# A change to a kernel

A Trainium2 kernel in raw Bass for eight cores. Each change is traced through the code before it is run; then its result is given, and at the end why.

## The inputs

From the reference program:

~~~python
kernel_name = 'mk_seq_preln_d1_jaxref_4096_63f434'
def setup_inputs(seed: int = 0):
    np.random.seed(seed)
    _w = jnp.asarray
    def _L0_attn_setup():
        import jax, jax.numpy as jnp
        import numpy as np
        HIDDEN = 4096
        NHQ = 32
        NHKV = 8
        HEAD_DIM = HIDDEN // NHQ
        THETA = 10000.0
        def _rope(x, theta_base):
            b, h, s, d = x.shape
            inv_freq = 1.0 / theta_base ** (jnp.arange(0, d, 2, dtype=jnp.float32)[:d // 2] / d)
            freqs = jnp.arange(s, dtype=jnp.float32)[:, None] * inv_freq[None, :]
            cos = jnp.cos(freqs).astype(x.dtype)
            sin = jnp.sin(freqs).astype(x.dtype)
            x1, x2 = (x[..., :d // 2], x[..., d // 2:])
            return jnp.concatenate([x1 * cos - x2 * sin, x2 * cos + x1 * sin], axis=-1)
        key = jax.random.key(seed)
        ks = jax.random.split(key, 5)
        std = 1.0 / np.sqrt(HIDDEN)
        x = jax.random.normal(ks[0], (2, 2048, HIDDEN), dtype=jnp.float32)
        Wq = jax.random.normal(ks[1], (HIDDEN, HIDDEN), dtype=jnp.float32) * std
        Wk = jax.random.normal(ks[2], (HIDDEN, NHKV * HEAD_DIM), dtype=jnp.float32) * std
        Wv = jax.random.normal(ks[3], (HIDDEN, NHKV * HEAD_DIM), dtype=jnp.float32) * std
        Wo = jax.random.normal(ks[4], (HIDDEN, HIDDEN), dtype=jnp.float32) * std
        return {'x': x, 'Wq': Wq, 'Wk': Wk, 'Wv': Wv, 'Wo': Wo}
    _L0_attn_in = _L0_attn_setup()
    def _L0_ffn_setup():
        import jax, jax.numpy as jnp
        import numpy as np
        LORA_R = 16
        SCALE = 16.0 / np.sqrt(16.0)
        NUM_EXPERTS = 4
        TOP_K = 2
        IN_F = 4096
        OUT_F = 4096
        key = jax.random.key(seed)
        k_x, k_a, k_b, k_r = jax.random.split(key, 4)
        x = jax.random.normal(k_x, (2, 2048, IN_F), dtype=jnp.float32)
        A = jax.random.normal(k_a, (NUM_EXPERTS, LORA_R, IN_F), dtype=jnp.float32) * (1.0 / np.sqrt(IN_F))
        B = jax.random.normal(k_b, (NUM_EXPERTS, OUT_F, LORA_R), dtype=jnp.float32) * 0.02
        Wr = jax.random.normal(k_r, (NUM_EXPERTS, IN_F), dtype=jnp.float32) * 0.02
        return {'x': x, 'A': A, 'B': B, 'Wr': Wr}
    _L0_ffn_in = _L0_ffn_setup()
    _d = {
        "L0_attn_x": _L0_attn_in["x"],
        "L0_attn_Wq": _L0_attn_in["Wq"],
        "L0_attn_Wk": _L0_attn_in["Wk"],
        "L0_attn_Wv": _L0_attn_in["Wv"],
        "L0_attn_Wo": _L0_attn_in["Wo"],
        "L0_ffn_A": _L0_ffn_in["A"],
        "L0_ffn_B": _L0_ffn_in["B"],
        "L0_ffn_Wr": _L0_ffn_in["Wr"],
    }
    _x0 = _d["L0_attn_x"]
    _d["L0_attn_x"] = jax.random.normal(jax.random.fold_in(jax.random.key(seed), 1), (8, 2048, 4096), dtype=_x0.dtype)
    del _x0
    return _d
~~~

## The kernel

This version passes the check below. Parts that the changes do not touch are left out, as marked.

~~~python
import numpy as np
import ml_dtypes
import concourse.bass as bass
import concourse.mybir as mybir
from concourse.bass_utils import run_bass_kernel_spmd
BFNP = ml_dtypes.bfloat16
F32 = mybir.dt.float32
F32R = mybir.dt.float32r
BF16 = mybir.dt.bfloat16
AX = mybir.AxisListType.X
OP = mybir.AluOpType
AF = mybir.ActivationFunctionType
NEG_SHIFT = -16.0
EPS = 1e-5
D = 4096
S = 2048
NCH = D // 128
NKV = 8
NG = 4
NT = S // 128
NE = 4
R = 16
ER = NE * R
EW = ER + NE + 1
SCL = float(1.0 / np.sqrt(128.0))
GQ = (1, 2, 3, 0)
TILES = tuple(4 * g + jl for g in range(NG) for jl in (3, 2, 1, 0))
STEPS = [(tp, j, i) for tp, j in enumerate(TILES) for i in range(j + 1)]
NSTEP = len(STEPS)
ENDS = [sum(j + 1 for j in TILES[:tp + 1]) - 1 for tp in range(NT)]
ONES_AT = {ENDS[tp] + 3: tp for tp in range(NT)}
OUT_AT = {ENDS[tp] + 5: tp for tp in range(NT)}
NTICK = NSTEP + 5
def stage_units(k):
    q = [(k, "Q", h, g) for h in range(4) for g in GQ]
    if k == 0:
        return [(k, c, 0, g) for g in range(NG) for c in "KV"] + q
    return q + [(k, c, 0, g) for c in "KV" for g in range(NG)]
UNITS = [u for k in range(NKV) for u in stage_units(k)]
NU = len(UNITS)
UNIT_NO = {u: n for n, u in enumerate(UNITS)}
ROPED = [u for u in UNITS if u[1] != "V"]
ROPE_NO = {u: n for n, u in enumerate(ROPED)}
HEADS = []
# ... lines 45 to 47 left out
HEAD_NO = {hd: n for n, hd in enumerate(HEADS)}
FIRST_UNIT = {hd: min(n for n, u in enumerate(UNITS) if u[:3] == hd) for hd in HEADS}
FINAL_UNIT = {hd: max(n for n, u in enumerate(UNITS) if u[:3] == hd) for hd in HEADS}
NBLK = 4 * len(HEADS)
def ropes_ready(k, g):
    need = [(k, "K", 0, gg) for gg in range(g + 1)] + [(k, "Q", h, g) for h in range(4)]
    return max(ROPE_NO[u] for u in need) + 1
def adds_of(tp):
    return max(1, TILES[tp])
ADDS_THROUGH = [sum(adds_of(t) for t in range(tp + 1)) for tp in range(NT)]
ADDS_STAGE = ADDS_THROUGH[-1]
def adds_at(step):
    k, s = divmod(step, NSTEP)
    tp, j, i = STEPS[s]
    before = ADDS_THROUGH[tp] - adds_of(tp)
    return k * ADDS_STAGE + before + max(1, i)
def blk_slot(b):
    return b if b < 8 else (b - 8) % 7
def blk_fill(b):
    return sum(1 for x in range(b + 1) if blk_slot(x) == blk_slot(b))
def unit_ticks(n):
    k, pos = divmod(n, 24)
    if n < 24 or (n < NU and pos >= 16):
        return 0, 0, 0
    if n < NU:
        return k - 1, NTICK * pos // 16, NTICK * (pos + 1) // 16
    u = n - NU
    first = 0 if u == 0 else min(NTICK, 16 + 5 * (u - 1))
    return 7, first, min(NTICK, 16 + 5 * u)
def by_dve(n):
    return 2 + n % 2
def evacs_dve(n):
    return sum(by_dve(m) for m in range(n))
def evacs_act(n):
    return 4 * n - evacs_dve(n)
NH = 39
NW = 3
NOUT = 8
NPU = NG * 32
def deltas_in(u):
    g, j = divmod(u, 32)
    if g == 0 or j < 2 or j > 10:
        return range(0)
    a = 0 if j == 2 else 2 + 4 * (j - 3)
    return range((g - 1) * 32 + a, (g - 1) * 32 + min(32, 2 + 4 * (j - 2)))
def build_program():
    nc = bass.Bass("TRN2", target_bir_lowering=False)
    x_d = nc.dram_tensor("x", [S, D], F32, kind="ExternalInput").ap()
    xt_d = nc.dram_tensor("xt", [NG, 32, 128, 512], F32, kind="ExternalInput").ap()
    wqkv_d = nc.dram_tensor("wqkv", [NKV, 6, 128, D], F32, kind="ExternalInput").ap()
    wo_d = nc.dram_tensor("wo", [32, 128, D], F32, kind="ExternalInput").ap()
    awr_d = nc.dram_tensor("awr", [128, NCH * EW], F32, kind="ExternalInput").ap()
    bcat_d = nc.dram_tensor("bcat", [128, D // 2], F32, kind="ExternalInput").ap()
    cost_d = nc.dram_tensor("cost", [128, S], F32, kind="ExternalInput").ap()
    sint_d = nc.dram_tensor("sint", [128, S], F32, kind="ExternalInput").ap()
    iden_d = nc.dram_tensor("iden", [128, 128], BF16, kind="ExternalInput").ap()
    idenf_d = nc.dram_tensor("idenf", [EW, EW], F32, kind="ExternalInput").ap()
    tri_d = nc.dram_tensor("tri", [128, 128], BF16, kind="ExternalInput").ap()
    out_d = nc.dram_tensor("out", [NG, 32, 128, 512], F32, kind="ExternalOutput").ap()
    wos_d = nc.dram_tensor("wos", [32, 128, D], BF16, kind="Internal").ap()
    ao_d = nc.dram_tensor("aod", [NG, 128, 28 * 512], BF16, kind="Internal").ap()
    backing_h = nc.sbuf_tensor("backing", [128, 212800], mybir.dt.uint8).__enter__()
    base_addr = nc.lookup_mloc(backing_h).addr
    def at(name, cols, dtype, off):
        size = 2 if dtype == BF16 else 4
        assert off + cols * size <= 212800 and off % 4 == 0
        return nc.alloc_sbuf_tensor_at(name, [128, cols], dtype, offset=base_addr + off)
    XQ = 131072
    EO = XQ + 28672
    KO = EO + 4096
    TO = KO + 8192
    WR = TO + 16384
    ES = WR + 14336
    RC = ES + 4096
    TT = RC + 2048
    CO = TT + 2048
# ... lines 124 to 154 left out
    cvals = small[:, 12:16]
    onec = small[:, 16:17]
    aoT = [at("aoT0", 28 * 512, BF16, 0), at("aoT1", 28 * 512, BF16, 3 * 32768)]
    h_off = ([28672, 30720] + [32768 + 2048 * i for i in range(16)]
# ... lines 159 to 164 left out
    AQ = XQ + 4096
    awr = at("awr_sb", NCH * EW, BF16, AQ)
    shift = at("shift", 512, F32, AQ + 4416)
    ssq = at("ssq", 512, F32, AQ + 4416 + 2048)
    sq = at("sq", 512, F32, AQ + 4416 + 4096)
    dring = [at("d0", 512, BF16, AQ + 4416 + 6144), at("d1", 512, BF16, TT), at("d2", 512, BF16, TT + 1024)]
    csum = at("csum", EW, F32, AQ + 4416 + 7168)
    idenf = at("idenf_sb", EW, F32, AQ + 4416 + 7168 + 288)
    bcat = at("bcat_sb", D // 2, BF16, EO)
    midsb = at("midsb", 512, F32, KO)
    gcm = at("gcm", 272, F32, KO + 2048)
    gtmp = at("gtmp", 272, F32, KO + 3136)
    gmidT = at("gmidT", 512, BF16, KO + 4224)
    gmid = at("gmid", 256, BF16, KO + 5248)
    gsm = at("gsm", 128, F32, KO + 5760)
    bank = [nc.psum_tensor(f"bank{i}", [128, 512], F32).__enter__()[:, :] for i in range(8)]
    pbank, sbank, obank = bank[0:2], bank[2:4], bank[4:6]
    nbank, mbank = bank[6], bank[7]
    lnbank = [b.bitcast(BF16) for b in bank[2:6]]
    mbank_bf = mbank.bitcast(BF16)
    dbank = bank[2:6]
    def sem(name):
        return nc.semaphore(name).__enter__()
    s_iden, s_tri, s_cos, s_sin, s_idf = (sem("iden_in"), sem("tri_in"), sem("cos_in"),
                                          sem("sin_in"), sem("idenf_in"))
    s_awr, s_bcat = sem("awr_in"), sem("bcat_in")
    s_x = [sem(f"x{i}_in") for i in range(4)]
    s_w = [sem(f"w{i}_in") for i in range(8)]
# ... lines 193 to 196 left out
    s_xl = [sem(f"xt{i}_in") for i in range(NOUT)]
    s_out = [sem(f"out{i}_done") for i in range(NOUT)]
    s_cv, s_bn, s_ag, s_nm = sem("consts"), sem("bnstats"), sem("bnaggr"), sem("nmean_done")
    s_ln1, s_rs, s_xn = sem("lnvar"), sem("negmr_done"), sem("normed")
    s_tp, s_evd, s_eva = sem("tile_transposed"), sem("xnT_by_dve"), sem("xnT_by_act")
    s_prj, s_blk = sem("unit_done"), sem("block_used")
    s_rr, s_rope = sem("rope_products"), sem("rope_done")
    s_vT, s_vtp, s_ve = sem("vT_evac"), sem("v_transposed"), sem("v_evac")
    s_sc, s_ex, s_tri_v, s_pv, s_es = (sem("scores_done"), sem("exp_done"), sem("tri_done"),
                                       sem("pv_done"), sem("rowsum_add"))
    s_n, s_ln, s_rcp, s_ao = sem("rowsum_bcast"), sem("rowsum_ln"), sem("rowsum_rcp"), sem("ao_done")
    s_wo, s_h, s_hb = sem("wo_unit_done"), sem("resid_done"), sem("h0_cast")
    s_shm, s_sh, s_d = sem("shift_mm"), sem("shift_done"), sem("d_done")
    s_sq, s_ss = sem("square_done"), sem("square_sum")
    s_mid, s_me, s_st, s_cs, s_csd = (sem("mid_mm"), sem("mid_evac"), sem("token_stats"),
                                      sem("colsum_mm"), sem("colsum_evac"))
    s_gv, s_gr, s_gx, s_gt, s_gte = (sem("gate_ops"), sem("rstd2_done"), sem("gate_exp"),
                                     sem("gmidT_mm"), sem("gmidT_evac"))
    s_dl, s_la = sem("delta_mm"), sem("delta_add")
    def qhead(k, g, hh, p0=0, p1=128):
        return qslot[(k % 2, g)][p0:p1, hh * 512:(hh + 1) * 512]
    def qtile(k, g, jl):
        return qslot[(k % 2, g)][:, :].rearrange("p (h t) -> p h t", t=512)[
            :, :, jl * 128:(jl + 1) * 128]
    def heads4(ap):
        return ap.rearrange("p (h q) -> p h q", q=128)
    def xchunk(g, ci):
        return xnT[:, (g * NCH + ci) * 512:(g * NCH + ci + 1) * 512]
    def x_fill(n):
        return (n % 4, n // 4 + 1) if n < 12 else ((n - 12) % 2, 4 + (n - 12) // 2)
    GATE_OPS = 18
    def tensor_program(e):
        def tile_transposes(n, q):
            src = xsn[x_fill(n)[0]]
            e.wait_ge(s_xn, 2 * n + q // 2 + 1)
            if n and q < by_dve(n - 1):
                e.wait_ge(s_evd, evacs_dve(n - 1) + q + 1)
            elif n:
                e.wait_ge(s_eva, evacs_act(n - 1) + q - by_dve(n - 1) + 1)
            for c in range(8):
                m = nc.tensor.transpose(lnbank[q][:, c * 128:(c + 1) * 128],
                                        src[:, (q * 8 + c) * 128:(q * 8 + c + 1) * 128],
                                        iden[:, :])
            m.then_inc(s_tp, 1)
        def score(step):
            k, s = divmod(step, NSTEP)
            tp, j, i = STEPS[s]
            g, jl = divmod(j, 4)
            if tp % 4 == 0 and i == 0:
                e.wait_ge(s_rope, ropes_ready(k, g))
            if step >= 2:
                e.wait_ge(s_ex, step - 1)
            nc.tensor.matmul(heads4(sbank[step % 2]), kt[:, i * 128:(i + 1) * 128],
                             qtile(k, g, jl), start=True, stop=True).then_inc(s_sc, 1)
        def values(step):
            k, s = divmod(step, NSTEP)
# ... lines 253 to 256 left out
            if i == 0 and tp % 4 == 0:
                e.wait_ge(s_ve, k * 4 + j // 4 + 1)
            e.wait_ge(s_ex, step + 1)
            if i == j:
                e.wait_ge(s_tri_v, t + 1)
            nc.tensor.matmul(obank[t % 2], vt[:, i * 128:(i + 1) * 128], ering[step % 4][:, :],
                             start=(i == 0), stop=(i == j)).then_inc(s_pv, 1)
        def row_sums(t):
            k, tp = divmod(t, NT)
            e.wait_ge(s_es, k * ADDS_STAGE + ADDS_THROUGH[tp])
            if t:
                e.wait_ge(s_ln, t)
            nc.tensor.matmul(nbank, onesr[:, :], esum[t % 2][:, :],
                             start=True, stop=True).then_inc(s_n, 1)
        def tick(k, s):
            if s < NSTEP:
                score(k * NSTEP + s)
            if s in ONES_AT:
                row_sums(k * NT + ONES_AT[s])
            if 2 <= s < NSTEP + 2:
                values(k * NSTEP + s - 2)
        def v_transposes(n):
            k, c, hh, g = UNITS[n]
            nv = k * 4 + g
            e.wait_ge(s_vT, nv + 1)
            if nv:
                e.wait_ge(s_ve, nv)
            for a in range(4):
                m = nc.tensor.transpose(mbank_bf[:, a * 128:(a + 1) * 128],
                                        tb[nv % 2][:, a * 128:(a + 1) * 128], iden[:, :])
            m.then_inc(s_vtp, 1)
        def tick_slots(n, span):
            k, a, b = unit_ticks(n)
            at_mm = {}
            for x in range(a, b):
                at_mm.setdefault((2 * (x - a) + 1) * span // (2 * (b - a)), []).append(x)
            return k, at_mm
        def bank_free(n):
            if n < 2:
                return
            u = UNITS[n - 2]
            if u[1] == "V":
                e.wait_ge(s_vT, u[0] * 4 + u[3] + 1)
            else:
                e.wait_ge(s_rr, 3 * (ROPE_NO[u] + 1))
        def delta(d):
            g, j = divmod(d, 32)
            if d % 32 == 0:
                e.wait_ge(s_gte, g + 1)
            if d == 0:
                e.wait_ge(s_bcat, 16)
            if d >= 4:
                e.wait_ge(s_la, d - 3)
            p0 = 64 * (j % 2)
            nc.tensor.matmul(dbank[d % 4], bcat[p0:p0 + 64, (j // 2) * 128:(j // 2 + 1) * 128],
                             gmidT[p0:p0 + 64, :], start=True, stop=True).then_inc(s_dl, 1)
        def mid_product(u):
            g, j = divmod(u, 32)
            e.wait_ge(s_d, u + 1)
            if u == 0:
                e.wait_ge(s_awr, 16)
            nc.tensor.matmul(mbank[0:EW, :], awr[:, j * EW:(j + 1) * EW], dring[u % 3][:, :],
                             start=(j == 0), stop=(j == 31)).then_inc(s_mid, 1)
        def shift_product(g):
            e.wait_ge(s_hb, g + 1)
            if g == 0:
                e.wait_ge(s_ve, 4 * NKV)
            else:
                e.wait_ge(s_me, g)
            nc.tensor.matmul(mbank, onesb[:, :], dring[(g * 32) % 3][:, :],
                             start=True, stop=True).then_inc(s_shm, 1)
        def column_sums():
            e.wait_ge(s_ln, NKV * NT)
            for ci in range(NCH):
                m = nc.tensor.matmul(nbank[:, 0:EW], onesb[:, :], awr[:, ci * EW:(ci + 1) * EW],
                                     start=(ci == 0), stop=(ci == NCH - 1))
            m.then_inc(s_cs, 1)
        def token_stats(g):
            e.wait_ge(s_me, g + 1)
            e.wait_ge(s_ss, 31 * (g + 1))
            if g == 0:
                e.wait_ge(s_csd, 1)
                e.wait_ge(s_idf, 16)
            else:
                e.wait_ge(s_gv, GATE_OPS * g)
            for t in range(4):
                nc.tensor.transpose(nbank[:, t * EW:(t + 1) * EW],
                                    midsb[0:EW, t * 128:(t + 1) * 128], idenf[0:EW, 0:EW])
            for t in range(4):
                m = nc.tensor.matmul(nbank[:, 4 * EW + t:4 * EW + t + 1],
                                     ssq[:, t * 128:(t + 1) * 128], onec[:, 0:1],
                                     start=True, stop=True)
            m.then_inc(s_st, 1)
        def gmid_transposes(g):
            e.wait_ge(s_gv, GATE_OPS * (g + 1))
            if g == 0:
                e.wait_ge(s_ex, NKV * NSTEP)
            else:
                e.wait_ge(s_la, g * 32)
            for p0 in (0, 64):
                for t in range(4):
                    m = nc.tensor.matmul(dbank[3][p0:p0 + 64, t * 128:(t + 1) * 128],
                                         gmid[:, t * 64:(t + 1) * 64], iden[:, :],
                                         start=True, stop=True)
            m.then_inc(s_gt, 1)
        e.wait_ge(s_iden, 16)
# ... lines 363 to 390 left out
        for u in range(NPU):
# ... lines 392 to 401 left out
            for ci in range(NCH):
                if j == 0 and ci == 28:
                    e.wait_ge(s_ao, 7 * NT + 4 * (g + 1))
                src = aoT[g % 2][:, ci * 512:(ci + 1) * 512] if ci < 28 else qhead(7, g, ci - 28)
                m = nc.tensor.matmul(pbank[u % 2], wob[u % NW][:, ci * 128:(ci + 1) * 128], src,
                                     start=(ci == 0), stop=(ci == NCH - 1))
                if ci == NCH - 1:
                    m.then_inc(s_wo, 1)
                for s in at_mm.get(ci, ()):
                    tick(ka, s)
                if u == 0 and ci == 15:
                    v_transposes(NU - 1)
                if ci % 8 == 5 and len(dl) > (ci // 8 - (4 - len(dl))) >= 0:
                    delta(dl[ci // 8 - (4 - len(dl))])
                if ci == 6 and j == 1 and g:
                    token_stats(g - 1)
                if ci == 8 and j == 2:
                    mid_product(u - 2)
                if ci == 12 and j == 2 and g:
                    gmid_transposes(g - 1)
                if ci == 16 and j == 1:
                    shift_product(g)
                if ci == 24 and u and j != 1:
                    mid_product(u - 1)
            if u == 31:
                column_sums()
        mid_product(NPU - 1)
        token_stats(NG - 1)
        gmid_transposes(NG - 1)
        for d in range(96, 128):
            delta(d)
    def scalar_program(e):
        def normalise(n, between):
# ... lines 435 to 443 left out
            e.wait_ge(s_nm, n + 1)
            nc.scalar.activation(negmr[p], nmean[p], AF.Identity, scale=rstd[p]).then_inc(s_rs, 1)
            e.wait_ge(s_rs, n + 1)
            nc.scalar.activation(xsn[b][:, 0:2048], xs[b][:, 0:2048], AF.Identity,
# ... lines 448 to 452 left out
        def evac_xnT(n):
            g, jl = divmod(n, 4)
            for q in range(by_dve(n), 4):
                dst = xnT[:, (g * NCH + q * 8) * 512:(g * NCH + q * 8 + 8) * 512].rearrange(
                    "p (a t) -> p a t", t=512)[:, :, jl * 128:(jl + 1) * 128]
                e.wait_ge(s_tp, 4 * n + q + 1)
                nc.scalar.activation(dst, heads4(lnbank[q]), AF.Identity).then_inc(s_eva, 1)
        def evac_vT(n):
            k, c, hh, g = UNITS[n]
            nv = k * 4 + g
            e.wait_ge(s_prj, n + 1)
            if k == 0:
                e.wait_ge(s_rope, ROPE_NO[(0, "K", 0, g)] + 1)
            else:
                e.wait_ge(s_rope, ROPE_NO[(k, "K", 0, NG - 1)] + 1)
            if nv >= 2:
                e.wait_ge(s_vtp, nv - 1)
            nc.scalar.activation(tb[nv % 2][:, :], pbank[n % 2], AF.Identity).then_inc(s_vT, 1)
        def evac_v(n):
            k, c, hh, g = UNITS[n]
            nv = k * 4 + g
            e.wait_ge(s_vtp, nv + 1)
            if k:
                e.wait_ge(s_pv, k * NSTEP)
            nc.scalar.activation(vt[:, g * 512:(g + 1) * 512], mbank_bf[:, 0:512],
                                 AF.Identity).then_inc(s_ve, 1)
        def exponentials(step):
            e.wait_ge(s_sc, step + 1)
            if step >= 4:
                e.wait_ge(s_pv, step - 3)
                e.wait_ge(s_es, adds_at(step - 4))
            nc.scalar.activation(ering[step % 4][:, :], sbank[step % 2], AF.Exp,
                                 bias=cvals[:, 3:4], scale=cvals[:, 2:3]).then_inc(s_ex, 1)
        def inverse_sums(t):
            e.wait_ge(s_n, t + 1)
            if t:
                e.wait_ge(s_ao, t)
            nc.scalar.activation(rcp[:, :], nbank, AF.Ln).then_inc(s_ln, 1)
            e.wait_ge(s_ln, t + 1)
            nc.scalar.activation(rcp[:, :], rcp[:, :], AF.Exp, scale=-1.0).then_inc(s_rcp, 1)
        def tick(k, s):
            if s < NSTEP:
                exponentials(k * NSTEP + s)
            if s in ONES_AT:
                inverse_sums(k * NT + ONES_AT[s])
        def square(u):
            g, j = divmod(u, 32)
            e.wait_ge(s_d, u + 1)
            if j == 0:
                if g:
                    e.wait_ge(s_st, g)
                else:
                    e.wait_ge(s_aod[1], 16 * 7)
                nc.scalar.activation(ssq[:, :], dring[u % 3][:, :], AF.Square).then_inc(s_sq, 1)
                return
            if 31 * g + j - 1 >= 1:
                e.wait_ge(s_ss, 31 * g + j - 1)
            nc.scalar.activation(sq[:, :], dring[u % 3][:, :], AF.Square).then_inc(s_sq, 1)
        def evac_mid(g):
            e.wait_ge(s_mid, 32 * (g + 1))
            if g:
                e.wait_ge(s_st, g)
            nc.scalar.activation(midsb[0:EW, :], mbank[0:EW, :], AF.Identity).then_inc(s_me, 1)
        def gate_rows(g):
            e.wait_ge(s_gv, GATE_OPS * g + 4)
            nc.scalar.activation(gsm[:, 16:20], gsm[:, 12:16], AF.Ln,
                                 bias=cvals[:, 0:1]).then_inc(s_gr, 1)
            e.wait_ge(s_gr, 2 * g + 1)
            nc.scalar.activation(gsm[:, 20:24], gsm[:, 16:20], AF.Exp,
                                 scale=cvals[:, 1:2]).then_inc(s_gr, 1)
            e.wait_ge(s_gv, GATE_OPS * g + 13)
            nc.scalar.activation(gsm[:, 64:80], gsm[:, 48:64], AF.Exp).then_inc(s_gx, 1)
        def evac_gmidT(g):
            e.wait_ge(s_gt, g + 1)
            if g:
                e.wait_ge(s_dl, 32 * g)
            nc.scalar.activation(gmidT[:, :], dbank[3], AF.Identity).then_inc(s_gte, 1)
        e.wait_ge(s_cv, 8)
        for n in range(NT):
            def between(n=n):
                if n:
                    evac_xnT(n - 1)
# ... lines 535 to 572 left out
            if g and j == 2:
                evac_gmidT(g - 1)
        square(NPU - 1)
        evac_mid(NG - 1)
        gate_rows(NG - 1)
        evac_gmidT(NG - 1)
    def vector_program(e):
        def stats(n):
            p = n % 2
            b, fill = x_fill(n)
            e.wait_ge(s_x[b], 16 * fill)
            if n:
                e.wait_ge(s_ag, n)
            for su in range(8):
                nc.vector.bn_stats(bst[:, 6 * su:6 * (su + 1)],
                                   xs[b][:, 512 * su:512 * (su + 1)]).then_inc(s_bn, 1)
            e.wait_ge(s_bn, 8 * (n + 1))
            if n >= 2:
                e.wait_ge(s_rs, n - 1)
            nc.vector.bn_aggr(agg[p], bst[:, :]).then_inc(s_ag, 1)
            e.wait_ge(s_ag, n + 1)
            nc.vector.tensor_scalar(nmean[p], agg[p][:, 0:1], -1.0, 0.0,
                                    OP.mult, OP.add).then_inc(s_nm, 1)
        def evac_xnT(n, q):
            g, jl = divmod(n, 4)
            dst = xnT[:, (g * NCH + q * 8) * 512:(g * NCH + q * 8 + 8) * 512].rearrange(
                "p (a t) -> p a t", t=512)[:, :, jl * 128:(jl + 1) * 128]
            e.wait_ge(s_tp, 4 * n + q + 1)
            nc.vector.tensor_copy(dst, heads4(lnbank[q])).then_inc(s_evd, 1)
        def rope(n):
# ... lines 603 to 614 left out
            elif (k == 0 and hh == 0 and g == GQ[0]) or (k and c == "Q" and hh == 0 and g == GQ[0]):
                e.wait_ge(s_vtp, 4 * k if k else 4)
            nc.vector.tensor_tensor(tb[0][:, :], p, cost[:, c0:c0 + 512], OP.mult).then_inc(s_rr, 1)
            nc.vector.tensor_tensor(tb[1][0:64, :], p[64:128, :], sint[64:128, c0:c0 + 512],
                                    OP.mult).then_inc(s_rr, 1)
            nc.vector.tensor_tensor(tb[1][64:128, :], p[0:64, :], sint[0:64, c0:c0 + 512],
                                    OP.mult).then_inc(s_rr, 1)
            if c == "K":
                dst = kt[:, c0:c0 + 512]
                if k:
                    e.wait_ge(s_sc, k * NSTEP)
            else:
                dst = qhead(k, g, hh)
# ... lines 628 to 631 left out
            e.wait_ge(s_rr, 3 * (no + 1))
            nc.vector.tensor_tensor(dst, tb[0][:, :], tb[1][:, :], OP.add).then_inc(s_rope, 1)
        def accumulate(step):
            k, s = divmod(step, NSTEP)
            tp, j, i = STEPS[s]
            t = k * NT + tp
            er = ering[step % 4]
            e.wait_ge(s_ex, step + 1)
            if i == j:
                nc.vector.tensor_tensor(heads4(er[:, :]), heads4(er[:, :]),
                                        tri[:, :].unsqueeze(1).broadcast_to([128, 4, 128]),
                                        OP.mult).then_inc(s_tri_v, 1)
                e.wait_ge(s_tri_v, t + 1)
            if i == 0 and j:
# ... lines 646 to 650 left out
            elif i == 1:
                nc.vector.tensor_tensor(esum[t % 2][:, :], ering[(step - 1) % 4][:, :], er[:, :],
                                        OP.add).then_inc(s_es, 1)
            else:
                e.wait_ge(s_es, adds_at(step) - 1)
                nc.vector.tensor_tensor(esum[t % 2][:, :], esumf[t % 2], er[:, :],
                                        OP.add).then_inc(s_es, 1)
        def attention_out(t):
            k, tp = divmod(t, NT)
            g, jl = divmod(TILES[tp], 4)
            e.wait_ge(s_rcp, t + 1)
            e.wait_ge(s_pv, k * NSTEP + ENDS[tp] + 1)
            nc.vector.tensor_tensor(qtile(k, g, jl), heads4(obank[t % 2]), heads4(rcp[:, :]),
                                    OP.mult).then_inc(s_ao, 1)
        def tick(k, s):
            if s in OUT_AT:
                attention_out(k * NT + OUT_AT[s])
            if s < NSTEP:
                accumulate(k * NSTEP + s)
        def residual(u):
            hs = h[u % NH]
            e.wait_ge(s_xl[u % NOUT], 16 * (u // NOUT + 1))
            e.wait_ge(s_wo, u + 1)
            nc.vector.tensor_tensor(hs[:, :], pbank[u % 2], hs[:, :], OP.add).then_inc(s_h, 1)
        def cast_first(g):
            u = g * 32
            e.wait_ge(s_h, u + 1)
            if u >= 3:
                e.wait_ge(s_mid, u - 2)
                e.wait_ge(s_sq, u - 2)
            else:
                e.wait_ge(s_aod[1], 16 * 7)
                e.wait_ge(s_aod[2], 16 * 7)
                e.wait_ge(s_aod[3], 16 * 7)
            nc.vector.tensor_copy(dring[u % 3][:, :], h[u % NH][:, :]).then_inc(s_hb, 1)
        def shift_copy(g):
            e.wait_ge(s_shm, g + 1)
            nc.vector.tensor_copy(shift[:, :], mbank).then_inc(s_sh, 1)
            e.wait_ge(s_sh, g + 1)
        def centre(u):
            e.wait_ge(s_h, u + 1)
            if u >= 3:
                e.wait_ge(s_mid, u - 2)
                e.wait_ge(s_sq, u - 2)
            elif u:
                e.wait_ge(s_vtp, 4 * NKV)
            nc.vector.tensor_tensor(dring[u % 3][:, :], h[u % NH][:, :], shift[:, :],
                                    OP.subtract).then_inc(s_d, 1)
        def gates(g):
            n0 = GATE_OPS * g
            mt = nbank[:, 0:4 * EW].rearrange("p (t v) -> p t v", v=EW)
            cm = gcm[:, :].rearrange("p (t v) -> p t v", v=EW - 1)
            tm = gtmp[:, :].rearrange("p (t v) -> p t v", v=EW - 1)
            lg = cm[:, :, ER:ER + NE]
            sums = [128, 4, EW - 1]
            four = [128, 4, NE]
            def row(c):
                return gsm[:, c:c + 4]
            def row3(c, shape):
                return row(c).unsqueeze(2).broadcast_to(shape)
            def grid(c):
                return gsm[:, c:c + 16].rearrange("p (t v) -> p t v", v=NE)
            e.wait_ge(s_st, g + 1)
            if g == 0:
                e.wait_ge(s_csd, 1)
            nc.vector.tensor_scalar(row(0).unsqueeze(2), mt[:, :, EW - 1:EW], 1.0 / D, 0.0,
                                    OP.mult, OP.add).then_inc(s_gv, 1)
            nc.vector.tensor_scalar(row(4), nbank[:, 4 * EW:4 * EW + 4], 1.0 / D, 0.0,
                                    OP.mult, OP.add).then_inc(s_gv, 1)
            e.wait_ge(s_gv, n0 + 2)
            nc.vector.tensor_tensor(row(8), row(0), row(0), OP.mult).then_inc(s_gv, 1)
            e.wait_ge(s_gv, n0 + 3)
            nc.vector.tensor_tensor(row(12), row(4), row(8), OP.subtract).then_inc(s_gv, 1)
            nc.vector.tensor_tensor(tm, csum[:, 0:EW - 1].unsqueeze(1).broadcast_to(sums),
                                    row3(0, sums), OP.mult).then_inc(s_gv, 1)
            e.wait_ge(s_gv, n0 + 5)
            nc.vector.tensor_tensor(cm, mt[:, :, 0:EW - 1], tm, OP.subtract).then_inc(s_gv, 1)
            e.wait_ge(s_gv, n0 + 6)
            e.wait_ge(s_gr, 2 * g + 2)
            nc.vector.tensor_tensor(cm, cm, row3(20, sums), OP.mult).then_inc(s_gv, 1)
            e.wait_ge(s_gv, n0 + 7)
            nc.vector.tensor_reduce(row(24), lg, AX, OP.max).then_inc(s_gv, 1)
            e.wait_ge(s_gv, n0 + 8)
            nc.vector.tensor_tensor(grid(32), lg, row3(24, four), OP.is_equal).then_inc(s_gv, 1)
            e.wait_ge(s_gv, n0 + 9)
            nc.vector.scalar_tensor_tensor(grid(32), grid(32), -1e30, lg,
                                           OP.mult, OP.add).then_inc(s_gv, 1)
            e.wait_ge(s_gv, n0 + 10)
            nc.vector.tensor_reduce(row(28), grid(32), AX, OP.max).then_inc(s_gv, 1)
            e.wait_ge(s_gv, n0 + 11)
            nc.vector.tensor_tensor(grid(80), lg, row3(28, four), OP.is_ge).then_inc(s_gv, 1)
            nc.vector.tensor_tensor(grid(48), lg, row3(24, four), OP.subtract).then_inc(s_gv, 1)
            e.wait_ge(s_gv, n0 + 13)
            e.wait_ge(s_gx, g + 1)
            nc.vector.tensor_tensor(grid(96), grid(64), grid(80), OP.mult).then_inc(s_gv, 1)
            e.wait_ge(s_gv, n0 + 14)
            nc.vector.tensor_reduce(row(112), grid(96), AX, OP.add).then_inc(s_gv, 1)
            e.wait_ge(s_gv, n0 + 15)
            nc.vector.reciprocal(row(116), row(112)).then_inc(s_gv, 1)
            e.wait_ge(s_gv, n0 + 16)
            nc.vector.scalar_tensor_tensor(grid(96), grid(96), 4.0, row3(116, four),
                                           OP.mult, OP.mult).then_inc(s_gv, 1)
            e.wait_ge(s_gv, n0 + 17)
            if g:
                e.wait_ge(s_gt, g)
            nc.vector.tensor_tensor(
                gmid[:, :].rearrange("p (t a r) -> p t a r", t=4, a=NE),
                cm[:, :, 0:ER].rearrange("p t (a r) -> p t a r", r=R),
                grid(96).unsqueeze(3).broadcast_to([128, 4, NE, R]), OP.mult).then_inc(s_gv, 1)
        def add_delta(d):
            hs = h[d % NH]
            e.wait_ge(s_dl, d + 1)
            nc.vector.tensor_tensor(hs[:, :], dbank[d % 4], hs[:, :], OP.add).then_inc(s_la, 1)
        nc.vector.memset(onesf[:, :], 1.0).then_inc(s_cv, 1)
        nc.vector.memset(onesb[:, :], 1.0 / 128.0).then_inc(s_cv, 1)
        nc.vector.memset(onec[:, :], 1.0).then_inc(s_cv, 1)
        nc.vector.memset(cvals[:, 0:1], EPS).then_inc(s_cv, 1)
        nc.vector.memset(cvals[:, 1:2], -0.5).then_inc(s_cv, 1)
# ... lines 769 to 790 left out
        for u in range(NPU):
# ... lines 792 to 807 left out
            if u == 31:
                e.wait_ge(s_cs, 1)
                nc.vector.tensor_scalar(csum[:, :], nbank[:, 0:EW], 128.0, 0.0,
                                        OP.mult, OP.add).then_inc(s_csd, 1)
        gates(NG - 1)
        for d in range(96, 128):
            add_delta(d)
    def sync_program(e):
        def load_x(n):
            b, fill = x_fill(n)
            if n >= 4:
                prev = max(m for m in range(n) if x_fill(m)[0] == b)
                e.wait_ge(s_tp, 4 * (prev + 1))
            e.dma_start(xs[b][:, :], x_d[n * 128:(n + 1) * 128, :]).then_inc(s_x[b], 16)
        def load_wo(u):
            buf = u % NW
            if u == 0:
                e.wait_ge(s_rope, len(ROPED))
                for i in range(4):
                    e.wait_ge(s_conv[i], 16 * 32)
            elif u == 2:
                e.wait_ge(s_prj, UNIT_NO[(7, "V", 0, 2)] + 1)
            elif u >= NW:
                e.wait_ge(s_wo, u - NW + 1)
            e.dma_start(wob[buf][:, :], wos_d[u % 32:u % 32 + 1, :, :]).then_inc(s_wol[buf], 16)
        def load_ao(g):
            if g == 0:
                e.wait_ge(s_prj, UNIT_NO[(7, "V", 0, 0)] + 1)
            elif g == 1:
                e.wait_ge(s_prj, NU)
            else:
                e.wait_ge(s_wo, 32 * (g - 1))
            e.wait_ge(s_aod[g], 16 * 7)
            e.dma_start(aoT[g % 2][:, :], ao_d[g:g + 1, :, :]).then_inc(s_aol[g % 2], 16)
        def load_xt(u):
            g, j = divmod(u, 32)
            if u < NH:
                e.wait_ge(s_prj, h_free[u] + 1)
            else:
                e.wait_ge(s_out[(u - NH) % NOUT], 16 * ((u - NH) // NOUT + 1))
            if u >= NOUT:
                e.wait_ge(s_h, u - NOUT + 1)
            e.dma_start(h[u % NH][:, :], xt_d[g:g + 1, j:j + 1, :, :]).then_inc(s_xl[u % NOUT], 16)
        def store(d):
            g, j = divmod(d, 32)
            e.wait_ge(s_la, d + 1)
            if d >= NOUT:
                e.wait_ge(s_out[d % NOUT], 16 * (d // NOUT))
            e.dma_start(out_d[g:g + 1, j:j + 1, :, :], h[d % NH][:, :]).then_inc(s_out[d % NOUT], 16)
        load_x(0)
        e.dma_start(iden[:, :], iden_d[:, :]).then_inc(s_iden, 16)
        e.dma_start(tri[:, :], tri_d[:, :]).then_inc(s_tri, 16)
# ... lines 860 to 865 left out
        for k in range(7):
            for g in range(NG):
                e.wait_ge(s_ao, k * NT + 4 * (g + 1))
                e.dma_start(ao_d[g:g + 1, :, k * 2048:(k + 1) * 2048],
                            qslot[(k % 2, g)][:, :]).then_inc(s_aod[g], 16)
        e.wait_ge(s_aod[3], 16 * 7)
        e.dma_start(idenf[0:EW, :], idenf_d[:, :]).then_inc(s_idf, 16)
        load_wo(0)
        load_wo(1)
# ... lines 875 to 891 left out
    def gpsimd_program(e):
# ... lines 893 to 916 left out
                conv += 1
        for i in (1, 2, 3):
            e.wait_ge(s_aod[i], 16 * 7)
        e.dma_start(awr[:, :], awr_d[:, :]).then_inc(s_awr, 16)
        for u in range(NPU):
            g, j = divmod(u, 32)
            if j:
                e.wait_ge(s_sq, u + 1)
                if 31 * g + j - 1:
                    e.wait_ge(s_ss, 31 * g + j - 1)
                nc.gpsimd.tensor_tensor(ssq[:, :], ssq[:, :], sq[:, :], OP.add).then_inc(s_ss, 1)
            if u == 30:
                e.wait_ge(s_pv, NKV * NSTEP)
                e.wait_ge(s_es, NKV * ADDS_STAGE)
                e.dma_start(bcat[:, :], bcat_d[:, :]).then_inc(s_bcat, 16)
    with nc.Block() as block:
        @block.tensor
        def _(e):
            tensor_program(e)
        @block.scalar
        def _(e):
            scalar_program(e)
        @block.vector
        def _(e):
            vector_program(e)
        @block.sync
        def _(e):
            sync_program(e)
        @block.gpsimd
        def _(e):
            gpsimd_program(e)
# ... lines 948 to 963 left out
def column_blocks(w):
    n = w.shape[1] // 128
    return np.ascontiguousarray(
        w.reshape(NCH, 128, n, 128).transpose(2, 1, 0, 3).reshape(n, 128, D))
# ... lines 968 to 1006 left out
~~~

## The check

Each version is built for the chip and then run in the instruction-level simulator with its race detector on. The run must end, and the outputs must be finite and agree with the reference within bounds. A version can fail by a data race, a semaphore race, a deadlock, NaN or inf, wrong values, a read of memory that it has not written, or a refusal by the build. The simulator fills memory that was never written with NaN and refuses most reads of bytes that still belong to an earlier tile. The race detector takes semaphore waits and drains, with what follows from them, as order. Queue order serves between TensorE's matmuls and transposes, except in the row-tile case below; on another engine it does not order a compute instruction's write after an earlier compute instruction's read, whatever the distance. It also counts as data races, when nothing orders them, two engines on one PSUM bank and 32-partition quadrant, reads included; two matmuls from different row tiles of one tiling mode into one bank and quadrant; and two Pool instructions in which different Q7 cores both read or both write the same 16 partitions, the cores being counted from each operand's start partition. A wait on an engine's compute instruction covers its earlier compute instructions. Most reads of SBUF or PSUM bytes last written under another tensor's name are refused, padding included.

## Change 1, to the kernel above

~~~diff
--- before.py
+++ after.py
@@ -90,6 +90,10 @@
         return range(0)
     a = 0 if j == 2 else 2 + 4 * (j - 3)
     return range((g - 1) * 32 + a, (g - 1) * 32 + min(32, 2 + 4 * (j - 2)))
+def by_pool(d):
+    return d >= 96 and d % 3 == 2
+def pool_adds(d):
+    return sum(1 for x in range(96, d) if by_pool(x))
 def build_program():
     nc = bass.Bass("TRN2", target_bir_lowering=False)
     x_d = nc.dram_tensor("x", [S, D], F32, kind="ExternalInput").ap()
@@ -170,6 +174,7 @@
     dring = [at("d0", 512, BF16, AQ + 4416 + 6144), at("d1", 512, BF16, TT), at("d2", 512, BF16, TT + 1024)]
     csum = at("csum", EW, F32, AQ + 4416 + 7168)
     idenf = at("idenf_sb", EW, F32, AQ + 4416 + 7168 + 288)
+    spare = [shift, sq]
     bcat = at("bcat_sb", D // 2, BF16, EO)
     midsb = at("midsb", 512, F32, KO)
     gcm = at("gcm", 272, F32, KO + 2048)
@@ -212,7 +217,8 @@
                                       sem("colsum_mm"), sem("colsum_evac"))
     s_gv, s_gr, s_gx, s_gt, s_gte = (sem("gate_ops"), sem("rstd2_done"), sem("gate_exp"),
                                      sem("gmidT_mm"), sem("gmidT_evac"))
-    s_dl, s_la = sem("delta_mm"), sem("delta_add")
+    s_dcp = sem("delta_copy")
+    s_dl, s_la, s_lap = sem("delta_mm"), sem("delta_add"), sem("delta_add_pool")
     def qhead(k, g, hh, p0=0, p1=128):
         return qslot[(k % 2, g)][p0:p1, hh * 512:(hh + 1) * 512]
     def qtile(k, g, jl):
@@ -224,7 +230,7 @@
         return xnT[:, (g * NCH + ci) * 512:(g * NCH + ci + 1) * 512]
     def x_fill(n):
         return (n % 4, n // 4 + 1) if n < 12 else ((n - 12) % 2, 4 + (n - 12) // 2)
-    GATE_OPS = 18
+    GATE_OPS = 19
     def tensor_program(e):
         def tile_transposes(n, q):
             src = xsn[x_fill(n)[0]]
@@ -306,7 +312,9 @@
             if d == 0:
                 e.wait_ge(s_bcat, 16)
             if d >= 4:
-                e.wait_ge(s_la, d - 3)
+                e.wait_ge(s_la, d - 3 - pool_adds(d - 3))
+            if pool_adds(d - 3):
+                e.wait_ge(s_dcp, pool_adds(d - 3))
             p0 = 64 * (j % 2)
             nc.tensor.matmul(dbank[d % 4], bcat[p0:p0 + 64, (j // 2) * 128:(j // 2 + 1) * 128],
                              gmidT[p0:p0 + 64, :], start=True, stop=True).then_inc(s_dl, 1)
@@ -331,20 +339,27 @@
                 m = nc.tensor.matmul(nbank[:, 0:EW], onesb[:, :], awr[:, ci * EW:(ci + 1) * EW],
                                      start=(ci == 0), stop=(ci == NCH - 1))
             m.then_inc(s_cs, 1)
-        def token_stats(g):
-            e.wait_ge(s_me, g + 1)
-            e.wait_ge(s_ss, 31 * (g + 1))
+        def token_squares(g):
+            e.wait_ge(s_ss, 30 * (g + 1))
             if g == 0:
                 e.wait_ge(s_csd, 1)
                 e.wait_ge(s_idf, 16)
             else:
                 e.wait_ge(s_gv, GATE_OPS * g)
             for t in range(4):
+                m = nc.tensor.matmul(nbank[:, 4 * EW + t:4 * EW + t + 1],
+                                     ssq[:, t * 128:(t + 1) * 128], onec[:, 0:1],
+                                     start=True, stop=True)
+            m.then_inc(s_st, 1)
+        def token_stats(g):
+            e.wait_ge(s_me, g + 1)
+            for t in range(4):
                 nc.tensor.transpose(nbank[:, t * EW:(t + 1) * EW],
                                     midsb[0:EW, t * 128:(t + 1) * 128], idenf[0:EW, 0:EW])
+            e.wait_ge(s_sq, 32 * (g + 1))
             for t in range(4):
-                m = nc.tensor.matmul(nbank[:, 4 * EW + t:4 * EW + t + 1],
-                                     ssq[:, t * 128:(t + 1) * 128], onec[:, 0:1],
+                m = nc.tensor.matmul(nbank[:, 4 * EW + 4 + t:4 * EW + 5 + t],
+                                     sq[:, t * 128:(t + 1) * 128], onec[:, 0:1],
                                      start=True, stop=True)
             m.then_inc(s_st, 1)
         def gmid_transposes(g):
@@ -413,6 +428,8 @@
                     v_transposes(NU - 1)
                 if ci % 8 == 5 and len(dl) > (ci // 8 - (4 - len(dl))) >= 0:
                     delta(dl[ci // 8 - (4 - len(dl))])
+                if ci == 30 and j == 0 and g:
+                    token_squares(g - 1)
                 if ci == 6 and j == 1 and g:
                     token_stats(g - 1)
                 if ci == 8 and j == 2:
@@ -425,6 +442,7 @@
                     mid_product(u - 1)
             if u == 31:
                 column_sums()
+        token_squares(NG - 1)
         mid_product(NPU - 1)
         token_stats(NG - 1)
         gmid_transposes(NG - 1)
@@ -500,27 +518,27 @@
             e.wait_ge(s_d, u + 1)
             if j == 0:
                 if g:
-                    e.wait_ge(s_st, g)
+                    e.wait_ge(s_st, 2 * g)
                 else:
                     e.wait_ge(s_aod[1], 16 * 7)
                 nc.scalar.activation(ssq[:, :], dring[u % 3][:, :], AF.Square).then_inc(s_sq, 1)
                 return
-            if 31 * g + j - 1 >= 1:
-                e.wait_ge(s_ss, 31 * g + j - 1)
+            if 30 * g + j - 1 >= 1:
+                e.wait_ge(s_ss, 30 * g + j - 1)
             nc.scalar.activation(sq[:, :], dring[u % 3][:, :], AF.Square).then_inc(s_sq, 1)
         def evac_mid(g):
             e.wait_ge(s_mid, 32 * (g + 1))
             if g:
-                e.wait_ge(s_st, g)
+                e.wait_ge(s_st, 2 * g)
             nc.scalar.activation(midsb[0:EW, :], mbank[0:EW, :], AF.Identity).then_inc(s_me, 1)
         def gate_rows(g):
-            e.wait_ge(s_gv, GATE_OPS * g + 4)
+            e.wait_ge(s_gv, GATE_OPS * g + 5)
             nc.scalar.activation(gsm[:, 16:20], gsm[:, 12:16], AF.Ln,
                                  bias=cvals[:, 0:1]).then_inc(s_gr, 1)
             e.wait_ge(s_gr, 2 * g + 1)
             nc.scalar.activation(gsm[:, 20:24], gsm[:, 16:20], AF.Exp,
                                  scale=cvals[:, 1:2]).then_inc(s_gr, 1)
-            e.wait_ge(s_gv, GATE_OPS * g + 13)
+            e.wait_ge(s_gv, GATE_OPS * g + 14)
             nc.scalar.activation(gsm[:, 64:80], gsm[:, 48:64], AF.Exp).then_inc(s_gx, 1)
         def evac_gmidT(g):
             e.wait_ge(s_gt, g + 1)
@@ -576,6 +594,13 @@
         evac_mid(NG - 1)
         gate_rows(NG - 1)
         evac_gmidT(NG - 1)
+        for d in range(96, 128):
+            if by_pool(d):
+                n = pool_adds(d)
+                e.wait_ge(s_dl, d + 1)
+                if n >= 2:
+                    e.wait_ge(s_lap, n - 1)
+                nc.scalar.activation(spare[n % 2][:, :], dbank[d % 4], AF.Identity).then_inc(s_dcp, 1)
     def vector_program(e):
         def stats(n):
             p = n % 2
@@ -710,47 +735,51 @@
                 return row(c).unsqueeze(2).broadcast_to(shape)
             def grid(c):
                 return gsm[:, c:c + 16].rearrange("p (t v) -> p t v", v=NE)
-            e.wait_ge(s_st, g + 1)
+            e.wait_ge(s_st, 2 * g + 1)
             if g == 0:
                 e.wait_ge(s_csd, 1)
+            nc.vector.tensor_scalar(row(4), nbank[:, 4 * EW:4 * EW + 4], 1.0 / D, 0.0,
+                                    OP.mult, OP.add).then_inc(s_gv, 1)
+            e.wait_ge(s_st, 2 * g + 2)
             nc.vector.tensor_scalar(row(0).unsqueeze(2), mt[:, :, EW - 1:EW], 1.0 / D, 0.0,
-                                    OP.mult, OP.add).then_inc(s_gv, 1)
-            nc.vector.tensor_scalar(row(4), nbank[:, 4 * EW:4 * EW + 4], 1.0 / D, 0.0,
                                     OP.mult, OP.add).then_inc(s_gv, 1)
             e.wait_ge(s_gv, n0 + 2)
             nc.vector.tensor_tensor(row(8), row(0), row(0), OP.mult).then_inc(s_gv, 1)
             e.wait_ge(s_gv, n0 + 3)
-            nc.vector.tensor_tensor(row(12), row(4), row(8), OP.subtract).then_inc(s_gv, 1)
+            nc.vector.tensor_tensor(row(8), row(4), row(8), OP.subtract).then_inc(s_gv, 1)
+            e.wait_ge(s_gv, n0 + 4)
+            nc.vector.scalar_tensor_tensor(row(12), nbank[:, 4 * EW + 4:4 * EW + 8], 1.0 / D,
+                                           row(8), OP.mult, OP.add).then_inc(s_gv, 1)
             nc.vector.tensor_tensor(tm, csum[:, 0:EW - 1].unsqueeze(1).broadcast_to(sums),
                                     row3(0, sums), OP.mult).then_inc(s_gv, 1)
-            e.wait_ge(s_gv, n0 + 5)
+            e.wait_ge(s_gv, n0 + 6)
             nc.vector.tensor_tensor(cm, mt[:, :, 0:EW - 1], tm, OP.subtract).then_inc(s_gv, 1)
-            e.wait_ge(s_gv, n0 + 6)
+            e.wait_ge(s_gv, n0 + 7)
             e.wait_ge(s_gr, 2 * g + 2)
             nc.vector.tensor_tensor(cm, cm, row3(20, sums), OP.mult).then_inc(s_gv, 1)
-            e.wait_ge(s_gv, n0 + 7)
+            e.wait_ge(s_gv, n0 + 8)
             nc.vector.tensor_reduce(row(24), lg, AX, OP.max).then_inc(s_gv, 1)
-            e.wait_ge(s_gv, n0 + 8)
+            e.wait_ge(s_gv, n0 + 9)
             nc.vector.tensor_tensor(grid(32), lg, row3(24, four), OP.is_equal).then_inc(s_gv, 1)
-            e.wait_ge(s_gv, n0 + 9)
+            e.wait_ge(s_gv, n0 + 10)
             nc.vector.scalar_tensor_tensor(grid(32), grid(32), -1e30, lg,
                                            OP.mult, OP.add).then_inc(s_gv, 1)
-            e.wait_ge(s_gv, n0 + 10)
+            e.wait_ge(s_gv, n0 + 11)
             nc.vector.tensor_reduce(row(28), grid(32), AX, OP.max).then_inc(s_gv, 1)
-            e.wait_ge(s_gv, n0 + 11)
+            e.wait_ge(s_gv, n0 + 12)
             nc.vector.tensor_tensor(grid(80), lg, row3(28, four), OP.is_ge).then_inc(s_gv, 1)
             nc.vector.tensor_tensor(grid(48), lg, row3(24, four), OP.subtract).then_inc(s_gv, 1)
-            e.wait_ge(s_gv, n0 + 13)
+            e.wait_ge(s_gv, n0 + 14)
             e.wait_ge(s_gx, g + 1)
             nc.vector.tensor_tensor(grid(96), grid(64), grid(80), OP.mult).then_inc(s_gv, 1)
-            e.wait_ge(s_gv, n0 + 14)
+            e.wait_ge(s_gv, n0 + 15)
             nc.vector.tensor_reduce(row(112), grid(96), AX, OP.add).then_inc(s_gv, 1)
-            e.wait_ge(s_gv, n0 + 15)
+            e.wait_ge(s_gv, n0 + 16)
             nc.vector.reciprocal(row(116), row(112)).then_inc(s_gv, 1)
-            e.wait_ge(s_gv, n0 + 16)
+            e.wait_ge(s_gv, n0 + 17)
             nc.vector.scalar_tensor_tensor(grid(96), grid(96), 4.0, row3(116, four),
                                            OP.mult, OP.mult).then_inc(s_gv, 1)
-            e.wait_ge(s_gv, n0 + 17)
+            e.wait_ge(s_gv, n0 + 18)
             if g:
                 e.wait_ge(s_gt, g)
             nc.vector.tensor_tensor(
@@ -758,6 +787,8 @@
                 cm[:, :, 0:ER].rearrange("p t (a r) -> p t a r", r=R),
                 grid(96).unsqueeze(3).broadcast_to([128, 4, NE, R]), OP.mult).then_inc(s_gv, 1)
         def add_delta(d):
+            if by_pool(d):
+                return
             hs = h[d % NH]
             e.wait_ge(s_dl, d + 1)
             nc.vector.tensor_tensor(hs[:, :], dbank[d % 4], hs[:, :], OP.add).then_inc(s_la, 1)
@@ -850,7 +881,10 @@
             e.dma_start(h[u % NH][:, :], xt_d[g:g + 1, j:j + 1, :, :]).then_inc(s_xl[u % NOUT], 16)
         def store(d):
             g, j = divmod(d, 32)
-            e.wait_ge(s_la, d + 1)
+            if by_pool(d):
+                e.wait_ge(s_lap, pool_adds(d) + 1)
+            else:
+                e.wait_ge(s_la, d + 1 - pool_adds(d))
             if d >= NOUT:
                 e.wait_ge(s_out[d % NOUT], 16 * (d // NOUT))
             e.dma_start(out_d[g:g + 1, j:j + 1, :, :], h[d % NH][:, :]).then_inc(s_out[d % NOUT], 16)
@@ -920,15 +954,22 @@
         e.dma_start(awr[:, :], awr_d[:, :]).then_inc(s_awr, 16)
         for u in range(NPU):
             g, j = divmod(u, 32)
-            if j:
+            if 1 <= j < 31:
                 e.wait_ge(s_sq, u + 1)
-                if 31 * g + j - 1:
-                    e.wait_ge(s_ss, 31 * g + j - 1)
+                if 30 * g + j - 1:
+                    e.wait_ge(s_ss, 30 * g + j - 1)
                 nc.gpsimd.tensor_tensor(ssq[:, :], ssq[:, :], sq[:, :], OP.add).then_inc(s_ss, 1)
             if u == 30:
                 e.wait_ge(s_pv, NKV * NSTEP)
                 e.wait_ge(s_es, NKV * ADDS_STAGE)
                 e.dma_start(bcat[:, :], bcat_d[:, :]).then_inc(s_bcat, 16)
+        for d in range(96, 128):
+            if by_pool(d):
+                hs = h[d % NH]
+                n = pool_adds(d)
+                e.wait_ge(s_dcp, n + 1)
+                nc.gpsimd.tensor_tensor(hs[:, :], spare[n % 2][:, :], hs[:, :],
+                                        OP.add).then_inc(s_lap, 1)
     with nc.Block() as block:
         @block.tensor
         def _(e):
~~~

### Trace

1. Hunks in order.
- `by_pool`, `pool_adds`: d in 96..127 with d%3==2 (98, 101, ..., 125), ten deltas.
- `spare = [shift, sq]`: two existing 512-column F32 SBUF tensors.
- New `s_dcp`, `s_lap`. `GATE_OPS` goes from 18 to 19.
- `delta`: its bank-free waits become `s_la` less pool adds, plus `s_dcp`.
- `token_stats` splits: `token_squares` takes ssq column sums into nbank columns 276..279; `token_stats` does transposes and sq column sums into 280..283. `s_st` rises twice per g.
- Calls: `token_squares(g-1)` at j==0, ci==30; the tail call precedes `mid_product(NPU-1)`.
- ACT: `square`, `evac_mid`, `gate_rows` counts; tail copies dbank to spare.
- DVE: gates reordered with one more op; `add_delta` skips pool deltas.
- SP: `store` waits. Pool: 30 adds per g, tail adds into h.

2. Constants. EW = 64+4+1 = 69, so 4*EW = 276, and columns reach 284, below 512. The gates ops are counted: row4 (1), row0 (2), row8 square (3), row8 subtract (4), row12 (5), tm (6), cm subtract (7), cm scale (8), row24 (9), is_equal (10), stt (11), row28 (12), is_ge (13), grid48 (14), grid96 (15), row112 (16), reciprocal (17), stt (18), gmid (19). Nineteen matches. `gate_rows` waits 5 for row12 and 14 for grid48: both right. The waits before each op are one behind: cm subtract waits n0+6 (tm), scale n0+7, row24 n0+8, and so on; gmid waits n0+18. tm reads row0, covered by n0+4.

3. Operand legality of the new stt: in0 is nbank (PSUM), in1 is row(8) (SBUF), output SBUF. One PSUM tensor input, as the Trainium skill's PSUM page permits. Row 8 is rewritten in place: `row(4) - row(8)` into row(8) is exact elementwise, after n0+3. Value: (ssq/D − mean²) + sq/D, the old variance split in two.

4. Sum of squares across a group. ACT j=0 writes ssq; Pool adds sq for j=1..30; sq for j=31 is left for PE. Count per g is 30, so `token_squares(g)` waits 30(g+1). Square at j waits 30g+j−1: at g=0, j=2, 1; at j=31, 30g+30, so sq's j=30 contents have been added. At g≥1, j=1 waits 30g, which is already met; who has read the old sq of j=31? PE in `token_stats(g-1)`. ACT square(32g) waits `s_st >= 2g`, which is the second increment of token_stats(g−1). Square(32g+1) follows on the ACT queue, and that wait precedes it. Closed by `e.wait_ge(s_st, 2 * g)`.

5. Does that j=0 wait deadlock? token_stats(g−1) is at j=1, ci=6 of PE. It needs s_me g (evac_mid g−1, from mid_product(32g−1) at j=0, ci=24) and s_sq 32g. Where ACT calls square(32g) is unprinted; the old code waited for the same point, `s_st >= g`, at j=1, ci=6. So the old dependency is unchanged. token_squares at j=0, ci=30 needs s_ss 30g: Pool's add of j=30, needing square(u=32g−2). The s_ss wait at square of j=31 is the same count. It also needs s_gv 19(g−1), which is gates(g−2), already needed by the earlier gmid transposes. For g=0 inside: csd. column_sums runs at the end of u=31; token_squares(0) runs at u=32, ci 30. DVE writes csd at its u=31 tail. Fine.

6. evac_mid(g) waits s_st 2g, i.e. token_stats(g−1), before midsb is rewritten. Right. nbank between token_squares and token_stats: DVE reads row4 after s_st 2g+1, while PE may be writing transposes and sq sums into nbank for token_stats. Is that a conflict in one bank? DVE's first op waits `s_st >= 2*g+1`, raised by the last token_squares matmul. PE then goes on to `token_stats(g)`, which waits s_me g+1 and s_sq, neither of which depends on DVE's row(4) read. nbank is one bank, all 128 partitions: `nc.tensor.transpose(nbank[:, ...])` writes all four quadrants. DVE reads `nbank[:, 276:280]` in the same quadrants.

7. Is some indirect order present? s_me comes from ACT's evac_mid, which follows s_mid 32(g+1), which follows mid_product(32g+31), which waits s_d = u+1. That orders centre(u) on DVE before the transposes, but centre(32g+31) precedes gates(g) in DVE order or, if not, the read still is not a predecessor unless DVE reads row4 before that centre. In the tail: token_squares(3), `mid_product(127)`, token_stats(3); DVE runs `gates(NG - 1)` after its loop, so after centre(127). The read thus follows centre(127) on DVE, and no signal from gates(3) reaches PE before token_stats(3): first is `s_gv` in gmid_transposes. So nothing orders PE's transposes after the row4 read, or the read after them. For g<3 the place of gates(g) is left out, but the tail's is printed.

8. Could timing save it? The detector takes semaphore order, so the pair counts regardless. The PSUM page also describes PE write against DVE read on one bank and quadrant as PSUM_COLLISION even at disjoint columns. Finding: unordered in one bank.

9. Accumulation bits: token_squares uses start=True over the bank's bits; single matmuls that overwrite, no accumulation open in nbank. Data of columns 276..279 survive the later clears, since only bits are cleared.

10. Tail deltas. by_pool(98): n=0, spare[0]=shift. Last reader of shift is centre(127), whose s_d PE and ACT wait on before s_dl 99. sq, spare[1], for d=101: read by PE in token_stats(3), before the deltas on PE, s_dl covers. Reuse at n≥2 waits `s_lap >= n-1`: n=2 waits 1, right. delta(d) reusing bank: d=102 needs 98 free; pool_adds(99)=1, s_dcp 1; s_la 99−1=98 covers through 97. Right. d=103: s_la 100−1=99, delta 99 done. s_la on one engine is in order.

11. ACT copying dbank[d%4] and DVE reading other banks: different banks; gmidT evac of dbank[3] precedes by the s_gte wait. PE's next matmul into that bank waits s_dcp. Gpsimd reads SBUF only. h slot: written by residual on DVE, ordered through s_h, s_d and mid to s_dl. Stores: for 98, s_lap 1; for 99, s_la 100−1=99. Both right. s_la and s_lap each have one incrementing engine.

12. load_xt waits and the store order are unaltered; s_out counts hold. delta's `pool_adds(d-3)` for d<99 is 0, leaving old waits.

13. Forecast: counts, buffers and the Pool tail close. The remaining fault is gates' early read of `nbank[:, 4 * EW:4 * EW + 4]` after the first s_st increment, against token_stats' writes to the same bank and quadrants, with no wait between. It is met in any group whose gates are not otherwise ordered, and certainly in the last. A data race in PSUM is expected.

Verdict before the run: it fails with a data race (chance of passing: 8 in 100).

### Result

The version failed with a data race.

~~~text
PsumBankConflict: PSUM bank conflict (core 0): DVE READ(bank6) and the earlier PE WRITE(bank6) both use PSUM bank 6, partitions 0-31, and nothing orders them: the earlier instruction is PE instruction #10228 and engine DVE is only synchronized with PE instructions through #10213.
Prior Instruction I-13815 :  PE Matmult out=[dt.float32@bank6_set+283:[[512, 128], [1, 1]]] in=[dt.float32@small_86_set+16:[[20, 128], [1, 1]], dt.float32@sq_134_set+384:[[512, 128], [1, 128]]] start_tensor_calc=True stop_tensor_calc=True tile_size=(128, 128) tile_position=(0, 0)  update:S[token_stats]++1
Current Instruction I-28989 : DVE TensorScalarPtr out=[dt.float32@gsm_146_set+4:[[128, 128], [1, 4]]] in=[dt.float32@bank6_set+276:[[512, 128], [1, 4]], 0.000244140625, 0] op0=AluOpType.mult reverse0=False op1=AluOpType.add reverse1=False apply_transpose=False is_tensor_scalar_addr=False is_scalar_tensor_tensor=False is_tensor_tensor_scan=False negate_second_output=False  update:S[gate_ops]++1
~~~

## Trying a fix

Steps 6 and 7 found it. The PE write at `bank6+283` is the last sq sum of `token_stats`; the DVE read at `+276` is `row(4)`, released by `2 * g + 1`. The read must wait for `2 * g + 2`; a PE wait on `s_gv` could deadlock, since the loop's `gates` call is unprinted.

~~~diff
--- before.py
+++ after.py
@@ -736,10 +736,9 @@
             def grid(c):
                 return gsm[:, c:c + 16].rearrange("p (t v) -> p t v", v=NE)
-            e.wait_ge(s_st, 2 * g + 1)
+            e.wait_ge(s_st, 2 * g + 2)
             if g == 0:
                 e.wait_ge(s_csd, 1)
             nc.vector.tensor_scalar(row(4), nbank[:, 4 * EW:4 * EW + 4], 1.0 / D, 0.0,
                                     OP.mult, OP.add).then_inc(s_gv, 1)
-            e.wait_ge(s_st, 2 * g + 2)
             nc.vector.tensor_scalar(row(0).unsqueeze(2), mt[:, :, EW - 1:EW], 1.0 / D, 0.0,
                                     OP.mult, OP.add).then_inc(s_gv, 1)
~~~

All three reads of `nbank` in `gates(g)` now follow the last write of `token_stats(g)`, and the next `token_squares` waits for all 19 gate operations. The wait names the same point of the PE program as the original `g + 1`, so no new cycle should arise. Counts and values stay unchanged. What remains is a second fault hidden behind this one, perhaps in the Pool tail or at a left-out call; the printed waits there close. Chance of passing: 90 in 100.

The patched version passed the check.

The run confirms that one later wait in `gates` closes the conflict; the patched version was not run on a chip. It is a cure: all reads of `nbank` in `gates(g)` now follow the last write of `token_stats(g)`. They are four, not the forecast's "All three": `row(4)`, `row(0)`, `row(12)` and the `cm` subtraction. Given up is the early `row(4)` read; the split sums and Pool tail stay. The deadlock feared from a PE wait rests on a left-out call and was not tried.

## Why change 1 failed

The check and the Trainium skill's PSUM page both go by bank and 32-partition quadrant, so disjoint columns of `nbank` do not protect a read. Before the change `s_st` rose once per group, after the last write, every read in `gates` followed it, and the next `token_stats` waited for those gate operations.

A chip would be harmed when the two overlap: the page gives `PSUM_COLLISION`, status 1004 and wrong data for colliding reads.

The trace in hindsight. Steps 6 and 7 decided it, and step 8 supplied the rule. Step 13 took the last group as the sure place. The message's PE numbers are 15 apart, which likely points inside the loop: after the last product of `j == 0` come seven products of `j == 1` and the eight instructions of `token_stats`; in the tail, nine instructions follow the last matmul of `token_squares`. The claim for the tail was not run alone. The patched version keeps the Pool and `s_dcp` tail, so the closures of steps 10 and 11 held in that simulator run. Step 5 rested partly on left-out ACT calls and said so.

To carry over. When one completion signal is split so that a reader may start earlier, check whether the writer's later writes stay out of the PSUM bank and quadrants being read, or are ordered with that read: they wait for it, or it waits for them, as in the patch. Disjoint columns are not enough.
